# A change to a kernel

A Trainium2 kernel in Tile. Each change is traced through the code before it is run; then its result is given, and at the end why.

## The inputs

The reference program's inputs, by name, type and shape:

~~~text
x: float32 [64, 32, 256]
ctx_1024: float32 [64, 257, 256]
L0_xattn_Wq: float32 [256, 256]
L0_xattn_bq: float32 [256]
L0_xattn_Wk: float32 [256, 256]
L0_xattn_bk: float32 [256]
L0_xattn_Wv: float32 [256, 256]
L0_xattn_bv: float32 [256]
L0_xattn_Wo: float32 [256, 256]
L0_xattn_bo: float32 [256]
L0_attn_Wqkv: float32 [256, 768]
L0_attn_bqkv: float32 [768]
L0_attn_Wout: float32 [256, 256]
L0_attn_bout: float32 [256]
L0_attn_Wgate: float32 [256, 256]
L0_attn_bgate: float32 [256]
L0_attn_pos_bias: float32 [40, 16]
L0_ffn_w_gate: float32 [768, 256]
L0_ffn_w_up: float32 [768, 256]
L0_ffn_w_down: float32 [256, 768]
L1_xattn_Wq: float32 [256, 256]
L1_xattn_bq: float32 [256]
L1_xattn_Wk: float32 [256, 256]
L1_xattn_bk: float32 [256]
L1_xattn_Wv: float32 [256, 256]
L1_xattn_bv: float32 [256]
L1_xattn_Wo: float32 [256, 256]
L1_xattn_bo: float32 [256]
L1_attn_Wqkv: float32 [256, 768]
L1_attn_bqkv: float32 [768]
L1_attn_W1p: float32 [256, 64]
L1_attn_W2p: float32 [256, 64]
L1_attn_plucker_scale: float32 [16]
L1_attn_Wout: float32 [256, 256]
L1_attn_bout: float32 [256]
L1_ffn_w1_w: float32 [1024, 256]
L1_ffn_w1_s: float32 [1024]
L1_ffn_w2_w: float32 [1024, 256]
L1_ffn_w2_s: float32 [1024]
L1_ffn_h1_w: float32 [1024, 1024]
L1_ffn_h1_s: float32 [1024]
L1_ffn_h2_w: float32 [1024, 1024]
L1_ffn_h2_s: float32 [1024]
L1_ffn_w3_w: float32 [256, 1024]
L1_ffn_w3_s: float32 [256]
~~~

## The kernel

This version passes the check below. Parts that the changes do not touch are left out, as marked.

~~~python
from contextlib import ExitStack
import numpy as np
import concourse.bass as bass
import concourse.tile as tile
from concourse import bass_isa, mybir
from concourse._compat import with_exitstack
from concourse.masks import make_identity
F32 = mybir.dt.float32
F32R = mybir.dt.float32r
I32 = mybir.dt.int32
I16 = mybir.dt.int16
AF = mybir.ActivationFunctionType
# ... lines 13 to 15 left out
B, L, D, S = 64, 32, 256, 257
H, HD = 16, 16
NT = B * L
P = 128
NTILE = NT // P
NST = NTILE // 4
# ... lines 22 to 51 left out
def tile_perceiver(ctx: ExitStack, tc: tile.TileContext, d: dict, out: bass.AP):
    nc = tc.nc
    const = ctx.enter_context(tc.tile_pool(name="const", bufs=1))
    small = ctx.enter_context(tc.tile_pool(name="small", bufs=3))
# ... lines 56 to 65 left out
    def mm_bank(i):
        return bank("mm") if i % 2 == 0 or "sc" not in ps else bank("sc")
    x = const.tile([P, NTILE, D], F32, tag="x", name="x")
# ... lines 69 to 113 left out
    mask0 = bc(causal, 1, 32)
# ... lines 115 to 159 left out
            nc.tensor.matmul(
                pm, lhsT=w[:, k, c0 : c0 + P], rhs=src[:, k, :], start=(k == 0), stop=(k == 1)
            )
        return pm
    def proj_qk(pool, w, c0, src, bias, tag):
        o = pool.tile([P, 2, ST], F32, tag=tag, name=tag, bufs=2)
        for m in range(2):
            pm = proj_T(w, c0 + m * P, src, m)
            nc.scalar.activation(o[:, m, :], pm, AF.Identity, bias=col(bias, m))
        return o
    def row2(pool, name):
        r2 = pool.tile([P, 2, D], F32, tag=f"r_{name}", name="row2", bufs=1)
        nc.gpsimd.tensor_copy(r2, bc(row(name), 1, 2))
        return r2
    def proj_v(w, c0, src, r2, vz):
        pm = bank("mm")
        for i in range(2):
            for k in range(2):
                nc.tensor.matmul(
                    pm[:, i * D : (i + 1) * D],
                    lhsT=src[:, k, i * P : (i + 1) * P],
                    rhs=w[:, k, c0 : c0 + D],
                    start=(k == 0), stop=(k == 1),
                )
        nc.vector.tensor_tensor(
            vz.rearrange("p i q c e -> p (i q) c e")[:, :, 0:3:2, :],
            pm.rearrange("p (q c e) -> p q c e", c=2, e=HD),
            r2.rearrange("p i (q c e) -> p (i q) c e", c=2, e=HD),
            ALU.add,
        )
    def pair_scores(qT, kb, extra=None):
        if "sc2" in ps:
            sc = ps["sc2"].tile([P, 2, 512], F32, tag="sc2", name="sc2")
        else:
            sc = ps["s4"].tile([P, 4, 512], F32, tag="s4", name="s4")[:, 0:2]
        for i in range(2):
            c0 = i * 256
            if extra is not None:
                lT, jb = extra
                for b in range(4):
                    at = i * P + b * L
                    for r in range(2):
                        rs = slice(64 * r, 64 * r + 64)
                        nc.tensor.matmul(
                            sc[b * L : (b + 1) * L, r, c0 : c0 + 256],
                            lhsT=lT[rs, at : at + L],
                            rhs=jb[rs, 4 * i + b].rearrange("p h s -> p (h s)"),
                            start=True, stop=False,
                        )
            for m in range(2):
                for b in range(4):
                    at = i * P + b * L
                    for r in range(2):
                        rs = slice(64 * r, 64 * r + 64)
                        nc.tensor.matmul(
                            sc[b * L : (b + 1) * L, r, c0 + m * P : c0 + (m + 1) * P],
                            lhsT=qT[rs, m, at : at + L],
                            rhs=kb[rs, m, 4 * i + b].rearrange("p h s -> p (h s)"),
                            start=extra is None, stop=extra is None or m == 1,
                        )
        return sc
    def pair_exp(pool, sc, mask):
        sm = pair_masked(pool, sc, mask)
        pair_shift(sm)
        nc.scalar.activation(sm, sm, AF.Exp)
        return sm
    def pair_masked(pool, sc, mask, bufs=2):
        sm = pool.tile([P, 32, L], F32, tag="sm", name="sm", bufs=bufs)
        nc.vector.tensor_tensor(
            sm, sc.rearrange("p r (x s) -> p (r x) s", s=L), mask, ALU.add
# ... lines 230 to 245 stand in the diff
        pt = pool.tile([P, 32, L], F32, tag="pt", name="pt", bufs=1)
        nc.vector.transpose(
            pt.rearrange("p x l -> p (x l)"), pe.rearrange("p x l -> p (x l)")
        )
        return pt
    def pair_spread(pool, pt, b0=0, b1=4, pb=None):
        if pb is None:
            pb = pool.tile([P, 32, 4, L], F32, tag="pb", name="pb", bufs=2)
        for b in range(b0, b1):
            nc.scalar.activation(pb[:, :, b, :], pt, AF.Copy, scale=bmask[:, b : b + 1])
        return pb
    def pair_sums(pool, pb, vz, gate=None, tag="o"):
        po = bank(tag)
        for i2 in range(2):
            for m in range(2):
                for h2 in range(2):
                    for j in range(4):
                        h8 = 2 * j + h2
                        nc.tensor.matmul(
                            po[32 * j : 32 * j + 32, i2 * 256 + m * P : i2 * 256 + (m + 1) * P],
                            lhsT=vz[:, i2, 4 * m + j, h2 : h2 + 2, :].rearrange("p c e -> p (c e)"),
                            rhs=pb[:, (h8 // 4) * 16 + i2 * 8 + m * 4 + h8 % 4].rearrange(
                                "p b l -> p (b l)"
                            ),
                            start=(h2 == 0), stop=(h2 == 1),
                        )
        oT = pool.tile([P, 2, 2, P], F32, tag="oT2", name="oT2", bufs=2)
        if gate is None:
            nc.scalar.copy(oT, po.rearrange("p (i m n) -> p i m n", i=2, m=2))
        else:
            nc.vector.tensor_tensor(
                oT, po.rearrange("p (i m n) -> p i m n", i=2, m=2),
                gate.rearrange("p m (i n) -> p i m n", i=2), ALU.mult,
            )
        return oT
    def pair_out(n, oT, w, tag="o"):
        py = bank(tag)
        for i2 in range(2):
            for m in range(2):
                nc.tensor.matmul(
                    py[:, i2 * D : (i2 + 1) * D], lhsT=oT[:, i2, m, :], rhs=w[:, m, :],
                    start=(m == 0), stop=(m == 1),
                )
        xs = x[:, 2 * n : 2 * n + 2, :]
        nc.vector.tensor_tensor(xs, py.rearrange("p (i e) -> p i e", i=2), xs, ALU.add)
    def absmax(dst, src):
        nc.vector.tensor_reduce(dst, src, AX.X, ALU.max, apply_absolute_value=True)
    def normalized(pool, n, stats):
        mv, rstd = stats
        xns = []
        for i in range(2):
            xn = pool.tile([P, D], F32, tag="xn", name="xn", bufs=4)
            nc.vector.tensor_scalar(
                xn, x[:, 2 * n + i, :], mv[:, i, 0:1], rstd[:, i : i + 1],
                ALU.subtract, ALU.mult,
            )
            xns.append(xn)
        return xns
    def transposed(xns, dst, mx=None):
        pt = bank("mm")
        for k in range(2):
            for i in range(2):
                nc.tensor.transpose(
                    pt[:, k * 2 * P + i * P : k * 2 * P + (i + 1) * P],
                    xns[i][:, k * P : (k + 1) * P], ident,
                )
        nc.scalar.copy(dst, pt.rearrange("p (k n) -> p k n", k=2))
        if mx is not None:
            absmax(mx, pt)
    def norm_T(pool, n, dst, mx=None):
        transposed(normalized(pool, n, ln_stats(2 * n, 2, "pr")), dst, mx)
# ... lines 317 to 328 left out
    def queries_from(pool, pm, bias):
        q = pool.tile([P, 2, 2 * P], F32, tag="qT", name="qT", bufs=2)
        for m in range(2):
            nc.scalar.activation(q[:, m, :], pm[:, m], AF.Identity, bias=col(bias, m))
        return q
    def keys2(pool, w, c0, src, bias):
        pm = proj2(w, c0, src)
        kb = pool.tile([P, 2, 8, 4, L], F32, tag="kb", name="kb", bufs=2)
        bh = bias_of_head[bias]
        for m in range(2):
            for h in range(4):
                nc.scalar.activation(
                    kb[:, m, :, h, :], pm[:, m].rearrange("p (b l) -> p b l", l=L),
                    AF.Identity, bias=bh[:, m, h : h + 1], scale=h4[:, h : h + 1],
                )
        return kb
    def add_row2(n, name):
        xs = x[:, 2 * n : 2 * n + 2, :]
        nc.gpsimd.tensor_tensor(xs, xs, bc(row(name), 1, 2), ALU.add)
    def attend2(pool, n, qT, kb, vz, mask, w, gate=None):
        pe = pair_exp(pool, pair_scores(qT, kb), mask)
        yield
        pb = pair_spread(pool, pair_weights(pool, pe))
        yield
        oT = pair_sums(pool, pb, vz, gate)
        yield
        pair_out(n, oT, w)
    j_lines = const.tile([P, P], F32, tag="j_lines", name="j_lines")
    own_head = const.tile([P, 8], F32, tag="own_head", name="own_head")
    def lines_matrices(pool):
        last = pool.tile([96, 6], F32, tag="last6", name="last6")
        nc.vector.tensor_reduce(
            last, jmat.rearrange("p (h c) -> p c h", c=6), AX.X, ALU.add, apply_absolute_value=True
        )
        place = pool.tile([96, 6], F32, tag="place", name="place")
        for c in range(6):
            nc.vector.tensor_copy(place[:, c : c + 1], last[:, 5 - c : 6 - c])
        to = pool.tile([96, 2, 2, 4, 8], F32, tag="to", name="to")
        nc.gpsimd.memset(to, 0.0)
        hh = h16.rearrange("p (m r h) -> p m r h", m=2, r=2)
        for r in range(2):
            for m in range(2):
                nc.vector.tensor_tensor(
                    to[:, r, m, :, 0:6], bc(hh[:, m, r], 2, 6), bc(place, 1, 4), ALU.mult
                )
        to = to.rearrange("p r m h c -> p (r m h c)")
        among = pool.tile([96, 2, 4], F32, tag="among", name="among")
        nc.vector.tensor_tensor(among, hh[:, :, 0], hh[:, :, 1], ALU.add)
        js = pool.tile([96, 96], F32, tag="js", name="js")
        nc.vector.tensor_scalar(js, jmat, col("plk")[:96], None, ALU.mult)
        pm = bank("mm")
        nc.tensor.matmul(pm[:96, :P], lhsT=js, rhs=to, start=True, stop=True)
        nc.tensor.matmul(
            pm[:, P : P + 8], lhsT=to, rhs=among.rearrange("p m h -> p (m h)"),
            start=True, stop=True,
        )
        half = pool.tile([96, P], F32, tag="half", name="half")
        nc.vector.tensor_copy(half, pm[:96, :P])
        nc.vector.tensor_copy(own_head, pm[:, P : P + 8])
        pm = bank("mm")
        nc.tensor.matmul(pm[:, :P], lhsT=to, rhs=half, start=True, stop=True)
        nc.vector.tensor_copy(j_lines, pm[:, :P])
    def inverse_root(pool, y, v):
        shape = list(v.shape)
        bits = pool.tile(shape, I32, tag="ir_b", name="ir_b")
        nc.vector.tensor_scalar(bits, v.bitcast(I32), 1, None, ALU.arith_shift_right)
        nc.vector.tensor_scalar(
            y.bitcast(I32), bits, -1.0, float(0x5F3759DF), ALU.mult, ALU.add
        )
# ... lines 398 to 407 stand in the diff
            vz = pool.tile([P, 2, 8, 3, HD], F32, tag=f"vz{i}", name=f"vz{i}", bufs=1)
            nc.gpsimd.memset(vz, 0.0)
            vzs.append(vz)
        i = 0
        while True:
            yield vzs[i % n]
            i += 1
    NF = F0 // P
    upto_x1 = ExitStack()
    w_f0 = upto_x1.enter_context(tc.tile_pool(name="w_f0", bufs=1, side="right"))
    wupT = w_f0.tile([P, 2, F0], F32, tag="wupT", name="wupT")
    wgtT = w_f0.tile([P, 2, F0], F32, tag="wgtT", name="wgtT")
    wdnT = w_f0.tile([P, NF, D], F32, tag="wdnT", name="wdnT")
    f0_xT = w_f0.tile([P, NST, 2, ST], F32, tag="f0_xT", name="f0_xT")
    f0_mx = w_f0.tile([P, NTILE // 2], F32, tag="f0_mx", name="f0_mx")
    def dequantize(pool):
        for name, dst, no, ni in (
            ("f0_gt", wgtT, F0, D), ("f0_up", wupT, F0, D), ("f0_dn", wdnT, D, F0),
        ):
            a = no // P
            w = pool.tile([P, a, ni], F32, tag="w", name="w", bufs=1)
            nc.sync.dma_start(w, d[name].rearrange("(a p) i -> p a i", p=P))
            nb = a * ni // 32
            wb = w.rearrange("p a (n e) -> p (a n) e", e=32)
            yield
            s = pool.tile([P, nb], F32, tag="s", name="s", bufs=1)
            nc.vector.tensor_reduce(s, wb, AX.X, ALU.max, apply_absolute_value=True)
            nc.vector.tensor_scalar(s, s, 1.0 / 7.0, 1e-12, ALU.mult, ALU.max)
            rs = pool.tile([P, nb], F32, tag="rs", name="rs", bufs=1)
            nc.vector.reciprocal(rs, s)
            yield
            nc.vector.tensor_tensor(wb, wb, bc(rs, 2, 32), ALU.mult)
            nc.vector.tensor_scalar(w, w, MAGIC, MAGIC, ALU.add, ALU.subtract)
            yield
            nc.vector.tensor_tensor(wb, wb, bc(s, 2, 32), ALU.mult)
            flat = dst.rearrange("p k n -> p (k n)")
            blocks = [(k, j) for k in range(ni // P) for j in range(a)]
            for n0 in range(0, len(blocks), 4):
                yield
                pt = bank("mm")
                for n, (k, j) in enumerate(blocks[n0 : n0 + 4]):
                    nc.tensor.transpose(
                        pt[:, n * P : (n + 1) * P], w[:, j, k * P : (k + 1) * P], ident
                    )
                nc.scalar.copy(flat[:, n0 * P : (n0 + 4) * P], pt)
    with (
        ExitStack() as psx,
        tc.tile_pool(name="w_l0", bufs=1) as wp,
        tc.tile_pool(name="l0", bufs=1) as pool,
    ):
        psum_plan(psx, mm=3, o=1, sc2=2)
        NP2 = NTILE // 2
        c_view = d["ctx32T"].rearrange("(k p) n -> p k n", p=P)
        cTs = {}
        def load_c(n):
            if n < NP2:
                cTs[n] = wp.tile([P, 2, 2 * P], F32, tag="cT", name="cT", bufs=3)
                nc.sync.dma_start(cTs[n], c_view[:, :, n * 2 * P : (n + 1) * 2 * P])
        x0_wq = load_w(wp, "x0_wq", D)
        load_c(0)
        x0_wk = load_w(wp, "x0_wk", D)
        x0_wv = load_w(wp, "x0_wv", D)
        load_x(1)
        load_c(1)
        x0_wo = load_w(wp, "x0_wo", D)
        load_x(2)
        load_c(2)
        load_x(3)
        a0_wqkv = load_w(wp, "a0_wqkv", 3 * D)
# ... lines 477 to 485 left out
        def pair_x0(n):
# ... lines 487 to 489 left out
            vz = next(vzs)
# ... lines 491 to 495 left out
            yield
            yield from attend2(pool, n, qT, kb, vz, mask0, x0_wo)
        def pair_a0(n):
# ... lines 499 to 501 left out
            vz = next(vzs)
# ... lines 503 to 512 left out
            yield
            yield from attend2(pool, n, qT, kb, vz, posb2, a0_wo, gate)
# ... lines 515 to 519 left out
        def go(i):
            if 0 <= i < len(gens):
                next(gens[i], None)
        go(0)
        for s in range(len(gens) + 3):
# ... lines 525 to 532 left out
            if s > 0:
                next(dequantizing, None)
                next(dequantizing, None)
        for _ in dequantizing:
# ... lines 537 to 545 left out
    last_c = const.tile([P, 2, B], F32, tag="last_c", name="last_c")
    ctx_v = d["ctxT"].rearrange("(k p) b s -> p k b s", p=P)
    for k in range(2):
        for b in range(0, B, 16):
# ... lines 550 to 578 left out
    with tc.tile_pool(name="f0", bufs=1, reuse_waits="tile") as pool:
        def scale_of(mx, tag, pre=None):
            m1 = small.tile([P, 1], F32, tag="m1", name="m1")
            nc.vector.tensor_reduce(m1, mx, AX.X, ALU.max)
# ... lines 583 to 599 left out
        NC = 2 * NF
# ... lines 601 to 604 left out
        def project(w, t, c, mx):
# ... lines 606 to 615 left out
            absmax(mx[:, c : c + 1], pm)
        mx = small.tile([P, NC], F32, tag="mx_g", name="mx", bufs=1)
        for c in range(NC):
            project(wgtT, g, c, mx)
            or_bits(weights_of(wck_pool, "wck", 3, *chunks[c]))
        checkp.close()
        sg, rg = scale_of(mx, "g")
        mxu = small.tile([P, NC], F32, tag="mx_u", name="mx", bufs=1)
        mxh = small.tile([P, NC], F32, tag="mx_h", name="mx", bufs=1)
# ... lines 625 to 635 left out
        mx = small.tile([P, NC], F32, tag="mx_o", name="mx", bufs=1)
        for c in range(NC):
# ... lines 638 to 641 left out
            absmax(mx[:, c : c + 1], um)
        shu = small.tile([P, 1], F32, tag="shu", name="shu", bufs=1)
        nc.vector.tensor_tensor(shu, sh, su, ALU.mult)
        so, ro = scale_of(mx, "o", shu)
# ... lines 646 to 677 left out
        tc.tile_pool(name="x1", bufs=1, reuse_waits="tile") as pool,
        tc.tile_pool(name="x1_dram", bufs=1, space=bass.MemoryType.DRAM) as dram,
    ):
# ... lines 681 to 687 left out
        def load_ctx(b2):
            if b2 < B // 2:
# ... lines 690 to 692 left out
        last_v = dram.tile([B, D], F32, tag="last_v", name="last_v")
        def last_values():
            pm = bank("mm")
            for k in range(2):
                nc.tensor.matmul(
                    pm[:B, :D], lhsT=last_c[:, k, :], rhs=x1_wv[:, k, :],
                    start=(k == 0), stop=(k == 1),
                )
            v = pool.tile([B, D], F32, tag="v_last", name="v_last")
            nc.vector.tensor_tensor(v, pm[:B, :D], row("x1_bv")[:B], ALU.add)
            nc.sync.dma_start(last_v, v)
        bs = [{} for _ in range(B)]
        ts = [{} for _ in range(NTILE)]
# ... lines 706 to 752 left out
        def scores(b):
            w = bs[b]
            qb, kb = ts[b // 4]["qb"], w["kb"]
            sc = ps["s4"].tile([P, 4, 512], F32, tag="s4", name="s4")
            for m in range(2):
                for r in range(4):
                    rs = slice(32 * r, 32 * r + 32)
                    nc.tensor.matmul(
                        sc[64 * m : 64 * m + 64, r, :S],
# ... lines 762 to 766 left out
            nc.vector.tensor_reduce(nm, sc[:, :, :S], AX.X, ALU.max, negate=True)
            w.update(sc=sc, nm=nm)
            w["pe"] = pool.tile([P, 4, S], F32, tag="pe", name="pe", bufs=2)
            w["sums"] = small.tile([P, 4], F32, tag="sums4", name="sums", bufs=3)
        def exps(b, r0, r1):
            w = bs[b]
            for r in range(r0, r1):
                nc.scalar.activation(
                    w["pe"][:, r, :], w["sc"][:, r, :S], AF.Exp, bias=w["nm"][:, r : r + 1],
                    accum_out=w["sums"][:, r : r + 1],
                )
        def weights(b):
            w = bs[b]
            pe, t, j = w["pe"], b // 4, b % 4
            rec = small.tile([P, 4], F32, tag="rec4", name="rec", bufs=3)
            nc.vector.reciprocal(rec, w["sums"])
            for r in range(4):
                nc.vector.tensor_scalar(
                    pe[:, r, :SK], pe[:, r, :SK], rec[:, r : r + 1], None, ALU.mult
# ... lines 786 to 789 left out
            for q in range(4):
                of = slice(q * L, (q + 1) * L)
                nc.gpsimd.tensor_tensor(
                    x4[j * L : (j + 1) * L, q // 2, :, q % 2], pe[of, :, SK], rec[of], ALU.mult
# ... lines 794 to 809 left out
        def weigh(b):
            t, j = b // 4, b % 4
            if j == 0:
                ts[t]["po"] = bank("o")
            po, vb, pT = ts[t]["po"], bs[b]["vb"], bs[b]["pT"]
            for m in range(2):
                for c in range(2):
                    for r in range(4):
                        nc.tensor.matmul(
                            po[32 * r : 32 * r + 32, j * P + m * 64 : j * P + (m + 1) * 64],
                            lhsT=vb[:, c, m * P + 32 * r : m * P + 32 * r + 32],
                            rhs=pT[:, c, r, m * 64 : (m + 1) * 64],
                            start=(c == 0), stop=(c == 1),
                        )
# ... lines 824 to 858 left out
        def close_out(t):
            py = bank("mm")
            for k in range(2):
                nc.tensor.matmul(
                    py[:, :D], lhsT=ts[t]["oT"][:, k, :], rhs=x1_wo[:, k, :],
                    start=(k == 0), stop=(k == 1),
                )
            nc.vector.tensor_tensor(x[:, t, :], py[:, :D], x[:, t, :], ALU.add)
        raws = {}
        def last_weights(i):
            if i < len(chunks):
                raws[i] = weights_of(pool, "raw", 2, *chunks[i])
            if i > 2 * NF:
                name, k, _ = chunks[i - 1]
                or_bits(raws[i - 1])
                if name in ("f1_w1", "f1_w2"):
                    if k == 0:
                        f1_first[name] = w_f1a.tile([P, 2, F1], F32R, tag=name, name=name)
                    nc.scalar.copy(f1_first[name][:, k, :], raws[i - 1])
            if i == len(chunks):
                all_bits()
        for b2 in range(3):
            load_ctx(b2)
        stats_of(0)
        normalize(0)
        inputs(0)
        queries(0)
        spread2(0)
        keys_m(0, 0)
        keys_m(0, 1)
        values(0)
        last_values()
        vzs = value_tiles(pool, 2)
        NP = 2 * H
        NP2 = NTILE // 2
        lns = []
        for i in range(2):
            ln = pool.tile([P, 2, H, 8], F32, tag=f"ln{i}", name=f"ln{i}")
            nc.gpsimd.memset(ln, 0.0)
            lns.append(ln)
        r2 = row2(pool, "a1_bv")
        jobs = [{} for _ in range(NP2)]
        def a1_stats(n):
            jobs[n]["stats"] = ln_stats(2 * n, 2, "pr")
        def a1_normalize(n):
            w = jobs[n]
            w["xns"] = normalized(pool, n, w["stats"])
            add_row2(n, "a1_bo")
            w["xT"] = pool.tile([P, 2, 2 * P], F32, tag="xT2", name="xT2", bufs=1)
        def points(n):
            w = jobs[n]
            p1 = pool.tile([P, 2, 2, 2, 16], F32, tag="p1", name="p1")
            p2 = pool.tile([P, 2, 2, 2, 16], F32, tag="p2", name="p2")
            pm = bank("mm")
            for i in range(2):
                for k in range(2):
                    nc.tensor.matmul(
                        pm[:, i * P : (i + 1) * P], lhsT=w["xT"][:, k, i * P : (i + 1) * P],
                        rhs=a1_wp[:, k, :], start=(k == 0), stop=(k == 1),
                    )
            pv = pm[:, : 2 * P].rearrange("p (i q m r c) -> p q i r m c", i=2, q=2, m=2, r=2)
            for q, pq in ((0, p1), (1, p2)):
                for i in range(2):
                    nc.scalar.copy(pq[:, i], pv[:, q, i])
            w["points"] = p1, p2
        def lines(n):
            w = jobs[n]
            p1, p2 = w["points"]
            a = p1.rearrange("p i r m (h c) -> p (i r m h) c", c=4)
            b = p2.rearrange("p i r m (h c) -> p (i r m h) c", c=4)
            w["ln"] = lns[n % 2]
            lv = w["ln"].rearrange("p i h c -> p (i h) c")[:, :, 0:6]
            tmp = pool.tile([P, NP, 6], F32, tag="lt", name="lt")
            c0 = 0
            for f in range(3):
                m = 3 - f
                fa = a[:, :, f : f + 1].to_broadcast([P, NP, m])
                fb = b[:, :, f : f + 1].to_broadcast([P, NP, m])
                sl = slice(c0, c0 + m)
# ... lines 938 to 943 stand in the diff
            nc.vector.tensor_reduce(w["ss"], tmp, AX.X, ALU.add)
        def unit_lines(n):
            w = jobs[n]
# ... lines 947 to 953 stand in the diff
            w = jobs[n]
            pt = bank("mm")
            for i in range(2):
                nc.tensor.transpose(
                    pt[:, i * P : (i + 1) * P], w["ln"][:, i].rearrange("p h c -> p (h c)"), ident
                )
            w["lT"] = pool.tile([P, 2 * P], F32, tag="lT", name="lT", bufs=1)
            nc.scalar.copy(w["lT"], pt[:, : 2 * P])
        def lines_J(n):
            w = jobs[n]
            pj = bank("mm")
            nc.tensor.matmul(pj[:, : 2 * P], lhsT=j_lines, rhs=w["lT"], start=True, stop=True)
            w["jT"] = pool.tile([P, 2 * P], F32, tag="jT", name="jT", bufs=1)
            nc.scalar.copy(w["jT"], pj[:, : 2 * P])
        def by_column(on_dve, dst, src, scale):
            if on_dve:
                nc.vector.tensor_scalar(dst, src, scale, None, ALU.mult)
            else:
                nc.scalar.activation(dst, src, AF.Copy, scale=scale)
        def spread_J(n, h0, h1, dve=()):
            w = jobs[n]
            if h0 == 0:
                w["jb"] = pool.tile([P, 8, 8, L], F32, tag="jb", name="jb", bufs=1)
            for h in range(h0, h1):
                by_column(
                    h in dve, w["jb"][:, :, h, :], w["jT"].rearrange("p (b l) -> p b l", b=8),
                    own_head[:, h : h + 1],
                )
        def a1_keys(n, m):
            w = jobs[n]
            if m == 0:
                w["kb"] = pool.tile([P, 2, 8, 4, L], F32, tag="kb2", name="kb2", bufs=1)
            pm = bank("mm")
            for k in range(2):
                nc.tensor.matmul(
                    pm[:, : 2 * P], lhsT=a1_wqkv[:, k, D + m * P : D + (m + 1) * P],
                    rhs=w["xT"][:, k, :], start=(k == 0), stop=(k == 1),
                )
            for h in range(4):
                nc.scalar.activation(
                    w["kb"][:, m, :, h, :], pm[:, : 2 * P].rearrange("p (b l) -> p b l", l=L),
                    AF.Identity, bias=bias_of_head["a1_bk"][:, m, h : h + 1], scale=h4[:, h : h + 1],
                )
        def a1_queries(n):
            w = jobs[n]
            w["qT"] = queries_from(pool, proj2(a1_wqkv, 0, w["xT"]), "a1_bq")
        def a1_values(n):
            w = jobs[n]
            w["vz"] = next(vzs)
            proj_v(a1_wqkv, 2 * D, w["xT"], r2, w["vz"])
        def a1_scores(n):
            w = jobs[n]
            sc = pair_scores(w["qT"], w["kb"], (w["lT"], w["jb"]))
            w["pe"] = pair_masked(pool, sc, mask0, bufs=1)
        def a1_spread(n, b0, b1, dve=()):
            w = jobs[n]
            if b0 == 0:
                w["pb"] = pool.tile([P, 32, 4, L], F32, tag="pb", name="pb", bufs=1)
            for b in range(b0, b1):
                by_column(b in dve, w["pb"][:, :, b, :], w["pt"], bmask[:, b : b + 1])
        firsts = {}
        def first_xT(n, i):
            if i == 0:
                firsts[n] = ln_stats(2 * n, 2, "pr")
            elif i == 1:
                firsts[n] = normalized(pool, n, firsts[n])
            else:
                xT = pool.tile([P, 2, 2 * P], F32, tag="xT", name="xT", bufs=1)
# ... lines 1022 to 1028 stand in the diff
            elif k == 2:
                points(n)
                a1_keys(n, 0)
            elif k == 3:
                a1_keys(n, 1)
# ... lines 1034 to 1061 stand in the diff
                spread_J(n, 4 * (k - 6), 4 * (k - 5))
            elif k == 9:
                nc.scalar.activation(jobs[n]["pe"], jobs[n]["pe"], AF.Exp)
            elif k in (12, 13):
                a1_spread(n, 2 * (k - 12), 2 * (k - 11))
        with tc.manual_schedule(engines={nc.tensor.engine, nc.vector.engine, nc.scalar.engine, nc.gpsimd.engine}):
            for f in range(B):
                n1 = f // 8 + 1
                late = [(f - 12) // 8 - 1, (f - 12) % 8 + 8]
                early = [(f - 12) // 8, (f - 12) % 8]
                steps = [(n, k) for n, k in (late, early) if 0 <= n < NP2]
                swap = f % 8 == 5 and 0 <= (f - 13) // 8 - 1
                if not swap:
                    scores(f)
                if f >= 2:
                    weigh(f - 2)
                if swap:
                    scores(f)
                for n, k in steps:
                    if k == 1:
# ... lines 1082 to 1098 stand in the diff
                    turn(f - 1)
                for n, k in steps:
                    on_pe(n, k)
                if f >= 6 and f % 4 == 2:
                    close_turn((f - 6) // 4)
                if f >= 7 and f % 4 == 3:
                    close_out((f - 7) // 4)
                if n1 < NTILE // 2:
                    if f % 8 == 0:
                        stats_of(n1)
                    elif f % 8 == 3:
                        normalize(n1)
                    elif f % 8 == 4:
                        inputs(n1)
                    elif f % 8 == 5:
                        queries(n1)
                if f % 4 == 2 and f // 4 + 1 < NTILE:
                    spread2(f // 4 + 1)
                if 2 * NF + f <= len(chunks):
                    last_weights(2 * NF + f)
# ... lines 1119 to 1165 stand in the diff
    ps4.close()
    MF = F1 // P
    out_v = out.rearrange("(t p) e -> p t e", p=P)
    lost2 = small.tile([P, 1], F32, tag="lost2", name="lost2", bufs=1)
    nc.gpsimd.partition_all_reduce(lost2, lost1, P, bass_isa.ReduceOp.max)
    flag = small.tile([P, 1], I32, tag="flag", name="flag", bufs=1)
    nc.vector.tensor_scalar(flag, lost2, 0.0, None, ALU.is_gt)
    upto_f1.close()
    general = nc.values_load(flag[0:1, 0:1], min_val=0, max_val=1)
    def add_out(pool, t, po):
        y = pool.tile([P, D], F32, tag="y", name="y", bufs=2)
        nc.vector.tensor_tensor(y, po[:, :D], w3_s, ALU.mult)
        nc.vector.tensor_tensor(y, y, x[:, t, :], ALU.add)
        nc.sync.dma_start(out_v[:, t, :], y)
    def feed_forward_exact(ctx):
        psum_plan(ctx, tr=2, mm=4, o=2)
        wp = ctx.enter_context(tc.tile_pool(name="w_f1", bufs=1))
        pool = ctx.enter_context(tc.tile_pool(name="f1", bufs=1))
        w = dict(f1_first)
        for name, kt, n in F1_W[2:]:
            w[name] = wp.tile([P, kt, n], F32R, tag=name, name=name)
            v = d[name].rearrange("(k p) n -> p k n", p=P)
            step = F1 // n
            for k in range(0, kt, step):
                c = pool.tile([P, step, n], F32, tag="raw", name="raw", bufs=2)
                nc.sync.dma_start(c, v[:, k : k + step, :])
                nc.any.tensor_copy(w[name][:, k : k + step, :], c)
        def mm2(pm, w, k0, c0, hl, n, kt):
            for k in range(kt):
                for part in range(2):
                    nc.tensor.matmul(
                        pm, lhsT=w[:, k, c0 : c0 + P], rhs=hl[k][:, part, :],
                        start=(k == 0 and part == 0), stop=(k == kt - 1 and part == 1),
                    )
        def split(src, dst):
            nc.vector.tensor_copy(dst[:, 0, :], src)
            nc.vector.tensor_tensor(dst[:, 1, :], src, dst[:, 0, :].bitcast(F32), ALU.subtract)
        def parts():
            return pool.tile([P, 2, ST], F32R, tag="hl", name="hl", bufs=15)
        def input_of(st):
            mv, rstd = ln_stats(4 * st, 4, "st")
            xns = []
            for i in range(4):
                xn = pool.tile([P, D], F32, tag="xn", name="xn", bufs=4)
                nc.vector.tensor_scalar(
                    xn, x[:, 4 * st + i, :], mv[:, i, 0:1], rstd[:, i : i + 1],
                    ALU.subtract, ALU.mult,
                )
                xns.append(xn)
            xT = []
            for k in range(2):
                pt = bank("tr")
                for i in range(4):
                    nc.tensor.transpose(
                        pt[:, i * P : (i + 1) * P], xns[i][:, k * P : (k + 1) * P], ident
                    )
                hl = pool.tile([P, 2, ST], F32R, tag="xT", name="xT", bufs=2)
                parts_of(hl, pt)
                xT.append(hl)
            return xT
        xT = [first_x[:, k] for k in range(2)]
        for st in range(NST):
            if st > 0:
                xT = input_of(st)
            h = []
            for m in range(MF):
                pa = bank("mm")
                mm2(pa, w["f1_w1"], 0, m * P, xT, ST, 2)
                pb = bank("mm")
                mm2(pb, w["f1_w2"], 0, m * P, xT, ST, 2)
# ... lines 1236 to 1243 left out
            for name, sc in (("f1_h1", "h1_s"), ("f1_h2", "h2_s")):
                hn = []
                for m in range(MF):
# ... lines 1247 to 1249 left out
                    nc.scalar.activation(g, pm, AF.Gelu, scale=col(sc, m))
# ... lines 1251 to 1254 left out
            for i in range(4):
                po = bank("o")
                for k in range(MF):
                    for part in range(2):
                        nc.tensor.matmul(
                            po[:, :D], lhsT=h[k][:, part, i * P : (i + 1) * P],
                            rhs=w["f1_w3"][:, k, :],
                            start=(k == 0 and part == 0), stop=(k == MF - 1 and part == 1),
                        )
                add_out(pool, 4 * st + i, po)
    def feed_forward(ctx):
        psum_plan(ctx, tr=2, mm=2, sc=2, o=2)
# ... lines 1267 to 1269 left out
        for st in range(NST):
# ... lines 1271 to 1281 left out
            for name, sc in (("f1_h1", "h1_s"), ("f1_h2", "h2_s")):
                hn = pool.tile([P, MF, ST], F32, tag="h", name="h", bufs=2)
                for m in range(MF):
# ... lines 1285 to 1290 left out
                    nc.scalar.activation(hn[:, m, :], pm, AF.Gelu, scale=col(sc, m))
# ... lines 1292 to 1320 left out
    x1, a1, f1 = (lambda n: a["L1_xattn_" + n]), (lambda n: a["L1_attn_" + n]), (lambda n: a["L1_ffn_" + n])
# ... lines 1322 to 1356 left out
def kernel(**inputs):
    import concourse.bacc as _bacc
    from concourse.bass_utils import run_bass_kernel_spmd as _run
# ... lines 1360 to 1371 left out
    return np.asarray(r.results[0]["out_0_dram"]).reshape(B, L, D)
~~~

## The check

Each version is built for the chip and then run in the instruction-level simulator with its race detector on. The run must end, and the outputs must be finite and agree with the reference within bounds. A version can fail by a data race, a semaphore race, a deadlock, NaN or inf, wrong values, a read of memory that it has not written, or a refusal by the build. The simulator fills memory that was never written with NaN and refuses most reads of bytes that still belong to an earlier tile. Tile gives a tile its slot at its first write; tiles of one tag take their slots in the order in which the code first writes them, while other ready work may be reordered; a deadlock over slots is found when the kernel is built. The race detector takes semaphore waits and drains, with what follows from them, as order. Queue order serves between TensorE's matmuls and transposes, except in the row-tile case below; on another engine it does not order a compute instruction's write after an earlier compute instruction's read, whatever the distance. It also counts as data races, when nothing orders them, two engines on one PSUM bank and 32-partition quadrant, reads included; two matmuls from different row tiles of one tiling mode into one bank and quadrant; and two Pool instructions in which different Q7 cores both read or both write the same 16 partitions, the cores being counted from each operand's start partition. A wait on an engine's compute instruction covers its earlier compute instructions. Most reads of SBUF or PSUM bytes last written under another tensor's name are refused, padding included.

## Change 1, to the kernel above

~~~diff
--- before.py
+++ after.py
@@ -230,16 +230,25 @@
         )
         return sm
     def pair_shift(sm):
+        mx = pair_max(sm)
+        pair_less(sm, mx)
+    def pair_max(sm):
         mx = small.tile([P, 32], F32, tag="mx", name="mx")
         nc.vector.tensor_reduce(mx, sm, AX.X, ALU.max)
+        return mx
+    def pair_less(sm, mx):
         nc.vector.tensor_tensor(sm, sm, bc(mx, 2, L), ALU.subtract)
     def pair_weights(pool, pe):
         return pair_turn(pool, pair_scaled(pe))
     def pair_scaled(pe):
+        return pair_times(pe, pair_rec(pe))
+    def pair_rec(pe):
         sums = small.tile([P, 32], F32, tag="sums", name="sums")
         nc.vector.tensor_reduce(sums, pe, AX.X, ALU.add)
         rec = small.tile([P, 32], F32, tag="rec2", name="rec2")
         nc.vector.reciprocal(rec, sums)
+        return rec
+    def pair_times(pe, rec):
         nc.vector.tensor_tensor(pe, pe, bc(rec, 2, L), ALU.mult)
         return pe
     def pair_turn(pool, pe):
@@ -398,10 +407,12 @@
         t = pool.tile(shape, F32, tag="ir_t", name="ir_t")
         h = pool.tile(shape, F32, tag="ir_h", name="ir_h")
         nc.vector.tensor_scalar(h, v, -0.5, None, ALU.mult)
-        for _ in range(3):
+        for i in range(3):
             nc.vector.tensor_tensor(t, y, y, ALU.mult)
             nc.vector.tensor_tensor(t, t, h, ALU.mult)
             nc.vector.scalar_tensor_tensor(y, t, 1.5, y, ALU.add, ALU.mult)
+            if i == 0:
+                yield
     def value_tiles(pool, n):
         vzs = []
         for i in range(n):
@@ -938,6 +949,7 @@
                 nc.vector.tensor_tensor(lv[:, :, sl], b[:, :, f + 1 : 4], fa, ALU.mult)
                 nc.vector.tensor_tensor(tmp[:, :, sl], a[:, :, f + 1 : 4], fb, ALU.mult)
                 c0 += m
+            yield
             nc.vector.tensor_tensor(lv, lv, tmp, ALU.subtract)
             nc.vector.tensor_tensor(tmp, lv, lv, ALU.mult)
             w["ss"] = pool.tile([P, NP], F32, tag="ss", name="ss", bufs=1)
@@ -947,7 +959,7 @@
             ss = w["ss"]
             nc.vector.tensor_scalar(ss, ss, 1e-24, None, ALU.max)
             rn = pool.tile([P, NP], F32, tag="rn", name="rn", bufs=1)
-            inverse_root(pool, rn, ss)
+            yield from inverse_root(pool, rn, ss)
             lv = w["ln"].rearrange("p i h c -> p (i h) c")[:, :, 0:6]
             nc.vector.tensor_tensor(lv, lv, bc(rn, 2, 6), ALU.mult)
         def lines_T(n):
@@ -1022,7 +1034,7 @@
                 transposed(firsts[n], xT)
                 for k in range(2):
                     parts_of(first_x[:, k, :, n * 2 * P : (n + 1) * 2 * P], xT[:, k, :])
-        def on_pe(n, k):
+        def on_pe(n, k, part=None):
             w = jobs[n]
             if k == 1:
                 transposed(w["xns"], w["xT"])
@@ -1034,28 +1046,37 @@
             elif k == 4:
                 a1_queries(n)
             elif k == 5:
-                lines_T(n)
-                a1_values(n)
-                lines_J(n)
+                if part in (None, 1):
+                    lines_T(n)
+                if part in (None, 0):
+                    a1_values(n)
+                if part in (None, 1):
+                    lines_J(n)
             elif k == 8:
                 a1_scores(n)
             elif k == 14:
                 w["oT"] = pair_sums(pool, w["pb"], w["vz"], tag="mm")
             elif k == 15:
                 pair_out(n, w["oT"], a1_wo, tag="mm")
-        def on_dve(n, k):
+        def on_dve(n, k, part):
             w = jobs[n]
-            if k == 0:
+            if k == 0 and part == 0:
                 a1_stats(n)
-            elif k == 3:
-                lines(n)
-            elif k == 4:
-                unit_lines(n)
+            elif k in (3, 4):
+                if part == 0:
+                    w["gen"] = lines(n) if k == 3 else unit_lines(n)
+                next(w["gen"], None)
             elif k == 9:
-                pair_shift(w["pe"])
+                if part == 0:
+                    w["mx"] = pair_max(w["pe"])
+                else:
+                    pair_less(w["pe"], w["mx"])
             elif k == 10:
-                pair_scaled(w["pe"])
-            elif k == 11:
+                if part == 0:
+                    w["rec"] = pair_rec(w["pe"])
+                else:
+                    pair_times(w["pe"], w["rec"])
+            elif k == 11 and part == 0:
                 w["pt"] = pair_turn(pool, w["pe"])
         def on_act(n, k):
             if k in (6, 7):
@@ -1082,17 +1103,21 @@
                         a1_normalize(n)
                 if f >= 5 and f % 4 == 1:
                     close_sums((f - 5) // 4)
-                exps(f, 0, 1)
+                if f < 12:
+                    exps(f, 0, 1)
                 if f + 1 < B:
                     keys_m(f + 1, 0)
                     keys_m(f + 1, 1)
                     if f % 2 == 1:
                         load_ctx((f + 5) // 2)
-                exps(f, 1, 4)
+                exps(f, 1 if f < 12 else 0, 4)
                 if f % 4 == 1:
                     last_row(f // 4)
                 if f >= 1:
                     weights(f - 1)
+                for n, k in steps:
+                    if f < B - 1:
+                        on_dve(n, k, 0)
                 if f + 1 < B:
                     values(f + 1)
                 if f >= 1:
@@ -1119,47 +1144,61 @@
                 if f in (41, 42, 43, 49, 50, 51):
                     first_xT((f - 41) // 8, (f - 41) % 8)
                 for n, k in steps:
-                    on_dve(n, k)
+                    if f < B - 2:
+                        on_dve(n, k, 1)
                 for n, k in steps:
                     on_act(n, k)
+            weigh(B - 2)
+            on_pe(6, 4)
+            on_dve(5, 10, 1)
             weights(B - 1)
-            weigh(B - 2)
+            on_pe(6, 5, 0)
             turn(B - 1)
-            on_pe(6, 4)
-            on_dve(6, 4)
-            on_act(5, 12)
+            on_dve(5, 11, 0)
             weigh(B - 1)
             close_sums(NTILE - 1)
-            on_pe(6, 5)
+            on_act(5, 12)
+            on_dve(6, 3, 0)
             close_turn(NTILE - 1)
+            on_dve(6, 3, 1)
+            close_out(NTILE - 1)
+            on_dve(7, 0, 0)
+            on_dve(6, 4, 0)
+            a1_normalize(7)
+            on_dve(6, 4, 1)
+            on_pe(7, 1)
+            on_pe(6, 5, 1)
             on_act(5, 13)
-            close_out(NTILE - 1)
-            on_dve(7, 0)
+            on_pe(7, 2)
+            on_pe(5, 14)
+            on_pe(7, 3)
             spread_J(6, 0, 8, dve=(0, 2, 4, 5, 6, 7))
-            a1_normalize(7)
-            on_pe(5, 14)
-            on_pe(7, 1)
+            on_dve(7, 3, 0)
+            on_dve(7, 3, 1)
+            on_pe(7, 4)
             on_pe(6, 8)
-            on_pe(7, 2)
-            on_dve(6, 9)
-            on_pe(7, 3)
+            on_dve(7, 4, 0)
+            on_dve(7, 4, 1)
+            on_pe(7, 5, 0)
+            on_dve(6, 9, 0)
+            on_dve(6, 9, 1)
+            on_pe(7, 5, 1)
             on_act(6, 9)
             on_pe(5, 15)
-            on_dve(7, 3)
-            on_dve(7, 4)
-            on_pe(7, 4)
-            on_dve(6, 10)
-            on_pe(7, 5)
             spread_J(7, 0, 8, dve=(0, 2, 4, 5, 6, 7))
-            on_dve(6, 11)
-            a1_spread(6, 0, 4, dve=(1, 3))
+            on_dve(6, 10, 0)
             on_pe(7, 8)
-            on_dve(7, 9)
+            on_dve(6, 10, 1)
+            on_dve(7, 9, 0)
+            on_dve(7, 9, 1)
+            on_act(7, 9)
+            on_dve(6, 11, 0)
+            a1_spread(6, 0, 4, dve=(1,))
+            on_dve(7, 10, 0)
+            on_dve(7, 10, 1)
             on_pe(6, 14)
-            on_act(7, 9)
-            on_dve(7, 10)
+            on_dve(7, 11, 0)
             on_pe(6, 15)
-            on_dve(7, 11)
             a1_spread(7, 0, 4, dve=(0, 2, 3))
             on_pe(7, 14)
             on_pe(7, 15)
~~~

### Trace

1. The diff, hunk by hunk.
 - Hunk 1 splits `pair_shift` into `pair_max` and `pair_less`, and `pair_scaled` into `pair_rec` and `pair_times`. It touches tags "mx", "sums", "rec2" of `small` (bufs=3).
 - Hunk 2 makes `inverse_root` a generator, with a yield after its first trip (tags "ir_b", "ir_t", "ir_h").
 - Hunks 3 and 4 make `lines` and `unit_lines` generators (tags "lt", "ss", "rn").
 - Hunks 5 and 6 give `on_pe` a part for k == 5, and `on_dve` a part for every k.
 - Hunk 7 moves `exps(f, 0, 1)` for f >= 12, and runs part 0 of `on_dve` before `values(f + 1)` when f < 63.
 - Hunk 8 runs part 1 when f < 62, and rewrites the tail. The tail touches tags "kb2", "sm", "xT2", "jb", "lT", "jT", "p1", "p2", "pt", "pb" and the vz tiles.

2. Hunk 1. Does each new name have a writer first? `w["mx"]` is set in part 0 of k = 9 and read in part 1 of the same k. `w["rec"]` likewise at k = 10. Three slots of `small` and one user per eight trips leave no reuse between the parts. The order inside each pair is as before, closed by `pair_less(w["pe"], w["mx"])` standing in the else branch.

3. Hunks 2 to 4. Are the generators run to the end? With k = 3, part 0 does `w["gen"] = lines(n)` and `next`, which stops at the yield after the f loop. Part 1 calls `next(w["gen"], None)`, which does the subtraction, the square and `w["ss"]`. With k = 4 the second `next` finishes trips 1 and 2 of the Newton loop and the multiply by rn. So `ss` exists before `unit_lines` asks for it. Whether another caller of `inverse_root` stands in the omitted lines cannot be seen; no printed line has one.

4. Loop indices. NTILE = 16, so NP2 = 8.
 - First trip with work, f = 12: early = (0, 0) and late = (-1, 8), the latter filtered out. Part 0 runs `a1_stats(0)`, which reads x tiles 0 and 1. `close_out(1)` ran at f = 11 as (11-7)//4 = 1.
 - Middle trip, f = 31: 19//8 = 2 and 19%8 = 3, so early = (2, 3) and late = (1, 11). `lines(2)` part 0 reads p1 and p2 written at f = 30, and `pair_turn` for 1 follows `pair_times` of f = 30.
 - f = 62: early (6, 2), late (5, 10). Part 0 of (5, 10) runs and part 1 is skipped; the tail has `on_dve(5, 10, 1)`.
 - f = 63: early (6, 3), late (5, 11). Both parts are skipped; the tail has `on_dve(5, 11, 0)`, `on_dve(6, 3, 0)` and `on_dve(6, 3, 1)`.
 No part is lost or doubled.

5. Hunk 7, `exps`. For f >= 12 the call `exps(f, 1 if f < 12 else 0, 4)` covers r = 0 to 3; for f < 12 the two calls cover 0 and then 1 to 3. All four sums are written either way before `weights(f)` one trip later.

6. The tail's single-slot tags, starting with xT2. `on_pe(7, 1)` writes xT2 for 7. Readers of xT2 for 6 are `points`, `a1_keys`, `a1_queries` at `on_pe(6, 4)` and `a1_values` at `on_pe(6, 5, 0)`. All are written before `on_pe(7, 1)`, so this tag closes.

7. p1 and p2: `on_pe(7, 2)` writes them for 7. Their readers for 6 are in `lines` before its yield, at `on_dve(6, 3, 0)`, earlier. The vz tile of 7 is that of 5 (two tiles in turn); `on_pe(5, 14)` reads it before `on_pe(7, 5, 0)` writes it. These close too.

8. kb2: `w["kb"] = pool.tile([P, 2, 8, 4, L], F32, tag="kb2", name="kb2", bufs=1)`. The tile for 6 was written at f = 62 and 63 (k = 2 and 3). Its reader is `a1_scores(6)`, that is `on_pe(6, 8)`, through `pair_scores(w["qT"], w["kb"], ...)`. In the loop k = 8 of n-1 falls at f = 12 + 8n and k = 2 of n at f = 14 + 8n, so the reader comes two trips before the next writer. In the old tail `on_pe(6, 8)` also stood before `on_pe(7, 2)`. The new tail reads: `on_pe(7, 2)`, `on_pe(5, 14)`, `on_pe(7, 3)`, `spread_J(6, ...)`, two `on_dve(7, 3, ...)`, `on_pe(7, 4)`, `on_pe(6, 8)`. Is it possible for the writer to come first?

9. The writer of kb2 for 7 is `nc.scalar.activation(w["kb"][:, m, :, h, :], ...)` on ScalarE, at `on_pe(7, 2)`. With one slot it needs the release of kb2 for 6, which depends on every accessor, the matmuls of `on_pe(6, 8)` among them. Those matmuls follow the `extra` matmuls whose rhs is `jb[rs, 4 * i + b]` over all eight h. jb for 6 comes from `spread_J(6, 0, 8, dve=(0, 2, 4, 5, 6, 7))`, so h = 1 and h = 3 go through `nc.scalar.activation` on ScalarE. That call stands after `on_pe(7, 2)`.

10. Might the scheduler put h = 1 and h = 3 first? The tail is inside `tc.manual_schedule(engines={nc.tensor.engine, nc.vector.engine, nc.scalar.engine, nc.gpsimd.engine})`, which names ScalarE, so its written order stands. The Trainium skill's PSUM page states that the ScalarE queue is strict FIFO. The chain is then: ScalarE's first kb2(7) activation waits for TensorE's scores(6); scores(6) waits for jb(6) at h = 1 and 3; those sit behind the kb2(7) activation on ScalarE. That is a cycle.

11. sm: `pair_masked(pool, sc, mask0, bufs=1)` gives one slot in pool x1. The tail has `on_dve(6, 10, 0)`, `on_pe(7, 8)`, `on_dve(6, 10, 1)`, and later `on_dve(6, 11, 0)`. `on_pe(7, 8)` issues on VectorE the first write of sm for 7, while sm for 6 is still to be multiplied by `pair_times` and read by `pair_turn`, both later on VectorE. In the old tail `on_dve(6, 11)` came before `on_pe(7, 8)`. VectorE's own queue would wait on its own later instruction: a second cycle.

12. The rest of the tail. lT and jT for 7 (`on_pe(7, 5, 1)`) and jb for 7 follow `on_pe(6, 8)`. pt for 7 follows `a1_spread(6, ...)`, and pb for 7 follows `on_pe(6, 14)`. Stats for 7 follow `close_out(NTILE - 1)`. None of these adds a fault.

13. Weighing. The generators, parts and loop indices hold. Two single-slot tags are taken by pair 7 before pair 6 has finished with them. kb2 is met first, at `on_pe(7, 2)`, and sm next, at `on_pe(7, 8)`. Both follow from the written order on engines under manual schedule and hold on every schedule that keeps it. Since a slot is given at first write and is not taken from a live tile, neither wrong data nor a race arises. The forecast is a deadlock over slots, found when the kernel is built.

Verdict before the run: it deadlocks (chance of passing: 3 in 100).

### Result

The version deadlocked.

~~~text
DeadlockException: Deadlock detected!
Tile kb2_10217 (needed by I-10221, InstActivation from kernel.py::1005) is waiting for a slot of tag 'kb2' (without tag= or offset=, a tile's tag is its name) of pool 'x1' (bufs=1); all of that tag's slots are held by kb2_9974.
Tile mm_10287 (needed by I-10288, InstMatmult from kernel.py::330) is waiting for a slot of tag 'mm' (without tag= or offset=, a tile's tag is its name) of pool 'ps_mm' (bufs=3); all of that tag's slots are held by mm_10218, mm_10225, mm_10260.
If the tiles on a line above must be live at the same time, raise bufs= for their tag or give some of them another tag.
  line 1408, in kernel: with tile.TileContext(nc) as tc:
~~~

## Trying a fix

Steps 8 to 10 found it: kb2_10217 waits for the one slot held by kb2_9974; mm_10287 waits behind unevacuated banks. Step 11 found sm's cycle. A repair can place the pair 7 writers of "kb2" and "sm" after pair 6's last readers; reordering needs no extra SBUF.

~~~diff
--- before.py
+++ after.py
@@ -1170,7 +1170,6 @@
             on_pe(6, 5, 1)
             on_act(5, 13)
-            on_pe(7, 2)
+            points(7)
             on_pe(5, 14)
-            on_pe(7, 3)
             spread_J(6, 0, 8, dve=(0, 2, 4, 5, 6, 7))
             on_dve(7, 3, 0)
@@ -1178,4 +1177,6 @@
             on_pe(7, 4)
             on_pe(6, 8)
+            a1_keys(7, 0)
+            on_pe(7, 3)
             on_dve(7, 4, 0)
             on_dve(7, 4, 1)
@@ -1188,10 +1189,10 @@
             spread_J(7, 0, 8, dve=(0, 2, 4, 5, 6, 7))
             on_dve(6, 10, 0)
+            on_dve(6, 10, 1)
+            on_dve(6, 11, 0)
             on_pe(7, 8)
-            on_dve(6, 10, 1)
             on_dve(7, 9, 0)
             on_dve(7, 9, 1)
             on_act(7, 9)
-            on_dve(6, 11, 0)
             a1_spread(6, 0, 4, dve=(1,))
             on_dve(7, 10, 0)
~~~

Both key writes for pair 7 now follow `on_pe(6, 8)`, and `on_pe(7, 8)` follows `on_dve(6, 11, 0)`, so kb2 and sm are free when taken. `points(7)` stays early for `on_dve(7, 3, 0)`. Each printed mm bank is evacuated inside its own call, so three suffice. No memory is added. A left-out caller of `inverse_root` or another hidden slot user is the remaining risk, and it is small. Chance of passing: 88 in 100.

The patched version passed the check.

The run confirms the patched order as a whole; it was not run on a chip. It cures the fault for the check and keeps the generators and parts. It gives up the early keys and scores of pair 7: both halves of `a1_keys(7)` now follow the scores of pair 6, and `on_pe(7, 8)` follows pair 6's scaling and turn. No run tested the two "sm" moves alone, so they are not proven necessary. Reordering is not the only possible repair of the "sm" wait: a second slot for "sm" would also break it, at a cost in SBUF. Evacuating each bank inside its own call does not by itself make three "mm" banks enough, since the failed version did that too. They suffice once ScalarE no longer stalls ahead of the evacuations.

## Why change 1 failed

The rule is one slot and a fixed written order: with `bufs=1`, the first write of the later pair waits for the last use of the earlier pair's tile, and an engine under `tc.manual_schedule` cannot pass its own waiting instruction. If that last use, or anything its engine must do first, needs work written behind the waiting write, the two wait for each other. It comes from the code and the message. Before the change, `on_pe(6, 8)` stood before `on_pe(7, 2)`, and `on_dve(6, 11)` before `on_pe(7, 8)`.

On a chip. The build stops while the instructions are being ordered, so no program exists and nothing reaches a chip.

The trace in hindsight. Steps 8 to 10 decided it, and they hold. The trace closed the cycle through jb at h = 1 and 3, which the code supports. It did not see the "mm" half of the message: three banks held, and TensorE stopped at what is likely the query projection of pair 7, ahead of the scores of pair 6, which closes a cycle even without jb. Step 11's "sm" cycle follows from the printed order, and the patched version no longer has it, but no run shows it alone. Step 10 leaned on the name `manual_schedule`; the result fits that reading.

To carry over. When a hand-written schedule is reordered to overlap two jobs, check for each tag whether the last use of the tile whose slot is needed is written before the first write that takes the slot. With `bufs=1` that is the tile just before it. Where it is written later, check that neither that use nor anything its engine must do first, the wait for a PSUM bank included, needs work behind the waiting write.
